# A change to a kernel

A Trainium2 kernel in raw Bass. Each change is traced through the code before it is run; then its result is given, and at the end why.

## The inputs

The reference program's inputs, by name, type and shape:

~~~text
x: float32 [8, 256, 128]
itok_B_0_7: int32 [8]
itok_B_0_3: int32 [8]
L0_cond_wi: float32 [512, 128]
L0_cond_wo: float32 [128, 512]
L0_cond_common_wi_a: float32 [16, 128]
L0_cond_common_wi_b: float32 [512, 16]
L0_cond_common_wo_a: float32 [16, 512]
L0_cond_common_wo_b: float32 [128, 16]
L0_cond_experts_wi_a: float32 [8, 16, 128]
L0_cond_experts_wi_b: float32 [8, 512, 16]
L0_cond_experts_wo_a: float32 [8, 16, 512]
L0_cond_experts_wo_b: float32 [8, 128, 16]
L0_ffn_Wg: float32 [4, 128, 4]
L0_ffn_bg: float32 [4, 4]
L0_ffn_W1: float32 [4, 128, 512]
L0_ffn_b1: float32 [4, 512]
L0_ffn_W2: float32 [4, 512, 128]
L0_ffn_b2: float32 [4, 128]
L1_cond_lora_A: float32 [4, 16, 128]
L1_cond_lora_B: float32 [4, 128, 16]
L1_cond_lang_embed: float32 [4, 128]
L1_ffn_w1_w: float32 [512, 128]
L1_ffn_w1_s: float32 [512]
L1_ffn_w2_w: float32 [512, 128]
L1_ffn_w2_s: float32 [512]
L1_ffn_h1_w: float32 [512, 512]
L1_ffn_h1_s: float32 [512]
L1_ffn_h2_w: float32 [512, 512]
L1_ffn_h2_s: float32 [512]
L1_ffn_w3_w: float32 [128, 512]
L1_ffn_w3_s: float32 [128]
~~~

## The kernel

This version passes the check below. Parts that the changes do not touch are left out, as marked.

~~~python
from contextlib import ExitStack
import concourse.bass as bass
from concourse import mybir
ACT = mybir.ActivationFunctionType
ALU = mybir.AluOpType
AX_X = mybir.AxisListType.X
F32 = mybir.dt.float32
F32R = mybir.dt.float32r
I32 = mybir.dt.int32
P = 128
BATCHES, SEQ, D = 8, 256, 128
TOKENS = BATCHES * SEQ
CHUNK = 512
CHUNKS = TOKENS // CHUNK
PER_CHUNK = CHUNK // SEQ
F = 512
FC = F // P
RANK = 16
LORA_EXPERTS, LANGS = 8, 4
COND_ALPHA = 2.0
EXPERTS, ROUNDS = 4, 4
STEPS = CHUNKS * EXPERTS
SQ = 32
BLOCKS = CHUNK // SQ
AHEAD = 4
LORA_W = D + F
SCRATCH = 6
MERGE_GROUPS = (((0, 0), (1, 0)),
# ... lines 29 to 34 left out
MERGED = tuple(m for group in MERGE_GROUPS for m in group)
MERGE_BANKS = (6, 7, 4, 5, 2, 3, 6, 7, 5, 6, 7, 5, 6, 7, 5, 6)
SUMS = ((0, 0), (1, 0), (0, 1), (1, 1), (2, 0), (3, 0), (2, 1), (3, 1), (4, 0), (4, 1), (5, 0), (7, 0), (6,
        0), (6, 1), (7, 1), (5, 1))
HIGHS = ((0, 0), (1, 0), (0, 1), (1, 1), (2, 0), (2, 1), (3, 1), (4, 0), (3, 0), (4, 1), (5, 0), (6, 0), (7,
         0), (5, 1), (6, 1), (7, 1))
LOWS = ((1, 0), (0, 1), (1, 1), (2, 0), (3, 0), (2, 1), (4, 0), (4, 1), (3, 1), (5, 0), (6, 0), (7, 0), (5,
        1), (6, 1), (7, 1))
MOE_ORDER = (0, 4, 1, 5, 2, 6, 3, 7)
FFN_PIECES = 3 + 2 * FC
WARM, KEEP_WARM = 13, 2
RING = 9
PREP = 3
PREP_AT = (2, 6, 10)
LATE = FFN_PIECES - PREP * (ROUNDS - 1)
MOE_PIECES = 2 * EXPERTS * F // F
V_B1, V_B2, V_S1, V_S2, V_H1, V_H2, V_S3, V_WG = 0, 16, 20, 24, 28, 32, 36, 37
V_N = V_WG + ROUNDS * EXPERTS
MERGES = 2 * BATCHES + 2
Y_COND = BATCHES
Y_MOE = Y_COND + ROUNDS * STEPS
ADD0 = 2
ADD_MOE = ADD0 + ROUNDS * STEPS
LO_MOE = 2 * ROUNDS * STEPS
Z_ALL = 2 * CHUNKS
GATE_OPS = 16
CONSTS = 5 + EXPERTS
GATE_HALF = 10
GATED, H1, H2, W3, PROJECT, MIXTURE = range(6)
FFN_UNITS = ([(GATED, 0, 0), (GATED, 0, 1), (MIXTURE, CHUNKS - 1, 0), (GATED, 0, 2), (GATED, 0, 3)]
# ... lines 65 to 71 left out
FFN_STAGES = ([(GATED, c) for c in range(CHUNKS - 1)] + [(PROJECT, CHUNKS - 1), (GATED, CHUNKS - 1)]
              + [(H1, c) for c in range(CHUNKS)] + [(H2, 0)]
              + [u for c in range(1, CHUNKS) for u in [(H2, c), (W3, c - 1)]] + [(W3, CHUNKS - 1)])
LAST_STAGE = (H2, CHUNKS - 1)
SLOTS = 5
def hidden_at(kind, c):
    return CHUNKS * kind + c
def wide_at(kind, c):
    return CHUNKS * (kind - H1) + c
def adaln_ffn(nc, x_t, batch_ids, cond_base, lora_all, lang_lora, lang_embed,
              moe_w, vecs, gate_bias, ffn_w, out_t):
    ctx = ExitStack()
    with ctx:
        def sb(name, shape, dt):
            return ctx.enter_context(nc.sbuf_tensor(name, shape, dt))
        def sem(name):
            return ctx.enter_context(nc.semaphore(name))
        x0 = sb("x0", [P, CHUNKS, CHUNK], F32)
        cur = sb("cur", [P, CHUNKS, CHUNK], F32)
        xhi = sb("xhi", [P, CHUNKS, CHUNK], F32R)
        xlo = sb("xlo", [P, CHUNKS, CHUNK], F32R)
        moe_hi = sb("moe_hi", [P, 2, EXPERTS * F], F32R)
        moe_lo = sb("moe_lo", [P, 2, EXPERTS * F], F32R)
        ffn_hi = sb("ffn_hi", [P, FFN_PIECES, F], F32R)
        ffn_lo = sb("ffn_lo", [P, FFN_PIECES, F], F32R)
        lang_hi = sb("lang_hi", [P, BATCHES, D], F32R)
        lang_lo = sb("lang_lo", [P, BATCHES, D], F32R)
        hid_hi = sb("hid_hi", [P, 2, FC, CHUNK], F32R)
        hid_lo = sb("hid_lo", [P, 2, FC, CHUNK], F32R)
# ... lines 101 to 108 left out
        low_any = sb("low_any", [P, 1], F32)
        emb = sb("emb", [P, BATCHES], F32)
        gbias = sb("gbias", [SQ, ROUNDS * EXPERTS], F32)
        wg_raw = sb("wg_raw", [P, ROUNDS, SQ], F32)
        wg = sb("wg", [P, ROUNDS, SQ], F32R)
        wg_now = sb("wg_now", [P, SQ], F32R)
        ids = sb("ids", [1, 2 * BATCHES], I32)
# ... lines 116 to 128 left out
        cw_dram = nc.dram_tensor("cw_dram", [2, EXPERTS * CHUNK], F32).ap()
# ... lines 130 to 138 left out
        bank = ctx.enter_context(nc.psum_tensor("bank", [P, 8, CHUNK], F32))
        COND, SPARE, GATE, LAST = 4, 6, 7, 3
# ... lines 141 to 160 left out
        y_done = sem("y_done")
        prod_done = sem("prod_done")
        add_done = sem("add_done")
        res_done = sem("res_done")
# ... lines 165 to 170 left out
        low_max_done, low_any_done = sem("low_max_done"), sem("low_any_done")
        proj_done, z_hi = sem("proj_done"), sem("z_hi")
        evac_done = sem("evac_done")
        gated_done, silu_done = sem("gated_done"), sem("silu_done")
# ... lines 175 to 179 left out
        def lora_rows(b, kind):
            first = 2 * RANK * (2 * (b % 2) + kind)
            return slice(first, first + 2 * RANK)
        def merged(b, kind):
            j = SUMS.index((b, kind)) % SCRATCH
            if j < 2:
                return prod[:, j, :]
            if j < 4:
                return stage[:, 4 * LORA_W + 8 * D + (j - 2) * F:4 * LORA_W + 8 * D + (j - 1) * F]
            return fifth[:] if j == 4 else act_out[:, 1, 1, :]
        def merge_bank(k):
            return MERGE_BANKS[k]
        def summed_in(at, k):
            return max([SUMS.index(MERGED[i]) + 1 for i in range(k) if merge_bank(i) == at], default=0)
        def lora_expert(queue, b):
            return queue.value_load(ids[0:1, b:b + 1], min_val=0, max_val=LORA_EXPERTS - 1)
        def expert_load(queue, b, e):
            queue.dma_start(lora[4 * RANK * (b % 2):4 * RANK * (b % 2 + 1), b // 2, :],
                            lora_all[bass.ds(e, 1), :, :].rearrange("e r n -> (e r) n")).then_inc(lora_in[b], 16)
        def lora_load(queue, b):
            expert_load(queue, b, lora_expert(queue, b))
        def first_load(queue, b):
            e = lora_expert(queue, b)
            for kind, arrived in enumerate((lora_in[b], first_out_in[b])):
                queue.dma_start(lora[lora_rows(b, kind), 0, :],
                                lora_all[bass.ds(e, 1), 2 * RANK * kind:2 * RANK * (kind + 1), :]
                                .rearrange("e r n -> (e r) n")).then_inc(arrived, 16)
        def x_load(queue, c):
            queue.dma_start(x0[:, c, :], x_t[:, c * CHUNK:(c + 1) * CHUNK]).then_inc(x_in[c], 16)
        def base_load(queue, kind):
            queue.dma_start(base[:, kind, :], cond_base[:, kind, :]).then_inc(base_in[kind], 16)
        def gate_bank(c):
            return SPARE + c % 2
        def gate_tile(c, at):
            return bank[0:SQ, gate_bank(c), at:at + BLOCKS * EXPERTS].rearrange("p (t e) -> p t e", e=EXPERTS)
        def gate_logit(c):
            return gate_tile(c, 0)
        def gate_beats(c):
            return bank[0:SQ, gate_bank(c), 64:320].rearrange("p (t i j) -> p t i j", i=EXPERTS, j=EXPERTS)
        def gate_wins(c):
            return gate_tile(c, 320)
        def gate_chosen(c):
            return gate_tile(c, 384)
        def gate_half(c):
            return gate_tile(c, 448)
        def gate_second(c):
            return bank[0:SQ, gate_bank(c), 0:BLOCKS]
        def lang_bank(half):
            return (COND + 1, SPARE)[half]
        def project_bank(c):
            return LAST if c == CHUNKS - 1 else SPARE
        def gated_bank(c, f):
            return (0, 2, 6, 4)[f] if c < CHUNKS - 1 else FC + 2 * (f % 2)
        def out_bank(c):
            return FC - 1 + FC * (c % 2)
        def out_parts(c):
            parts = 2 if c == CHUNKS - 1 else 1
            return [slice(i * CHUNK // parts, (i + 1) * CHUNK // parts) for i in range(parts)]
        def unsplit(t):
            return cw_all[:, t % 2, :, :] if t < CHUNKS else act_out[:].rearrange("p a b t -> p (a b) t")
        def l1_hidden(hidden, mixture, x, t):
            if t % SLOTS < 2:
                return hidden[:, t % SLOTS, :, :]
            return x if t % SLOTS == 4 else mixture[:, t % SLOTS - 2, :].rearrange("p (i t) -> p i t", t=CHUNK)
        def l1_hi(t):
            return l1_hidden(hid_hi, moe_hi, xhi, t)
        def l1_lo(t):
            return l1_hidden(hid_lo, moe_lo, xlo, t)
        def weight_piece(split, rnd, i):
            return split[:, bass.ds(PREP * rnd + i, 1), :].rearrange("p i f -> p (i f)")
        def raw_piece(rnd, i, last):
            if last:
                return ffn_raw[:, i, :]
            return ffn_raw[:, bass.ds(PREP * rnd + i, 1), :].rearrange("p i f -> p (i f)")
        def store_out(queue, c, t):
            queue.dma_start(out_t[:, c * CHUNK:(c + 1) * CHUNK][:, t], x0[:, c, t]).then_inc(out_done, 16)
        def batch_cols(b):
            return slice(SEQ * (b % PER_CHUNK), SEQ * (b % PER_CHUNK) + SEQ)
        @block.sync
        def _(sp):
            sp.dma_start(ids[:], batch_ids).then_inc(ids_in, 16)
            sp.dma_start(vec[:], vecs).then_inc(small_in, 16)
            sp.dma_start(gbias[:], gate_bias.to_broadcast([SQ, ROUNDS * EXPERTS])).then_inc(small_in, 16)
            sp.wait_ge(ids_in, 16)
            first_load(sp, 0)
# ... lines 265 to 275 left out
            for b in range(BATCHES):
                e = sp.value_load(ids[0:1, BATCHES + b:BATCHES + b + 1], min_val=0, max_val=LANGS - 1)
                sp.dma_start(lang_f[b // 4][:, b % 4, :],
                             lang_lora[bass.ds(e, 1), :, :].rearrange("e r n -> (e r) n")).then_inc(lang_in, 16)
                sp.dma_start(emb[:, b:b + 1],
                             lang_embed[bass.ds(e, 1), :].rearrange("e d -> d e")).then_inc(lang_in, 16)
            def store_gate(slot, turned, read, stored):
                sp.wait_ge(cw_turned, turned)
                if read is not None:
                    sp.wait_ge(cw_ready[slot], read)
                sp.dma_start(cw_dram[slot:slot + 1, :].rearrange("s (e t) -> (s e) t", t=CHUNK),
                             cw_row[0:EXPERTS, :])\
                  .then_inc(cw_stored, 16)
                sp.wait_ge(cw_stored, stored)
            def broadcast_gate(slot):
                sp.dma_start(cw_all[:, slot, :, :].rearrange("p e t -> p (e t)"),
                             cw_dram[slot:slot + 1, :].to_broadcast([P, EXPERTS * CHUNK])).then_inc(cw_ready[slot], 16)
            for slot in range(2):
                store_gate(slot, slot + 1, None, 16 * slot + 16)
                sp.wait_ge(moe_lo_done, max(MOE_ORDER.index(EXPERTS * slot + e) for e in range(EXPERTS)) + 1)
                broadcast_gate(slot)
            with sp.Fori(1, ROUNDS * CHUNKS // 2) as pair:
                read = sp.to_reg(16 * pair)
                counts = [(sp.to_reg(2 * pair + slot + 1), sp.to_reg(32 * pair + 16 * slot + 16),
# ... lines 300 to 309 left out
        def _(pool):
# ... lines 311 to 319 left out
            def merged_low(b, kind):
                pool.wait_ge(mer_hi_done, HIGHS.index((b, kind)) + 1)
                pool.tensor_tensor(mer_lo[:, b % AHEAD, kind, :], merged(b, kind),
                                   mer_hi[:, b % AHEAD, kind, :].bitcast(F32), ALU.subtract).then_inc(mer_lo_done, 1)
            def x0_low(c):
                pool.wait_ge(x0_hi, c + 1)
                pool.tensor_tensor(xlo[:, c, :], x0[:, c, :], xhi[:, c, :].bitcast(F32), ALU.subtract)\
                    .then_inc(x0_split[c], 1)
            def moe_low(i):
                piece = slice((i % EXPERTS) * F, (i % EXPERTS + 1) * F)
                pool.wait_ge(moe_hi_done, MOE_ORDER.index(i) + 1)
                pool.tensor_tensor(moe_lo[:, i // EXPERTS, piece], moe_raw[:, i // EXPERTS, piece],
                                   moe_hi[:, i // EXPERTS, piece].bitcast(F32), ALU.subtract)\
                    .then_inc(moe_lo_done, 1)
# ... lines 334 to 357 left out
            def mixture_add(rnd, s, last):
                n, c, e = STEPS * rnd + s, s // EXPERTS, s % EXPERTS
                if e == EXPERTS - 1:
                    return
                pool.wait_ge(prod_done, n + 1)
                pool.wait_ge(add_done, ADD0 + n)
                if last and e == 0:
                    pool.tensor_tensor(cur[:, c, :], cur[:, c, :], x0[:, c, :], ALU.add).then_inc(res_done, 1)
                    pool.wait_ge(res_done, c + 1)
                pool.tensor_tensor(cur[:, c, :], cur[:, c, :], prod[:, s % 2, :], ALU.add).then_inc(add_done, 1)
# ... lines 368 to 374 left out
            pool.dma_start(ffn_raw, ffn_w[:, 0:RING, :]).then_inc(ffn_in[0], 16)
            with pool.Fori(0, ROUNDS - 1) as rnd:
                for s in range(STEPS):
                    mixture_add(rnd, s, False)
            pool.wait_ge(ffn_lo_done, LATE)
            pool.dma_start(ffn_raw[:, 0:LATE, :], ffn_w[:, RING:FFN_PIECES, :]).then_inc(ffn_in[1], 16)
            for s in range(STEPS):
                mixture_add(ROUNDS - 1, s, True)
                if s == PREP_AT[LATE - 1] + 1:
                    pool.wait_ge(low_max_done, FFN_PIECES + 1)
                    pool.partition_all_reduce(low_any[:], low_row[:], P, bass.bass_isa.ReduceOp.max).then_inc(low_any_done, 1)
            for c in range(CHUNKS):
# ... lines 387 to 391 left out
                if c == 0:
                    pool.wait_ge(xhi_done, CHUNKS * ROUNDS)
                    pool.tensor_tensor(xlo[:, CHUNKS - 1, :], cur[:, CHUNKS - 1, :],
                                       xhi[:, CHUNKS - 1, :].bitcast(F32), ALU.subtract).then_inc(xs_done, 1)
        @block.tensor
        def _(pe):
            def product(out, w_hi, w_lo, r_hi, r_lo, start, stop):
                pe.matmul(out, w_hi, r_hi, start=start, stop=False)
                mm = pe.matmul(out, w_hi, r_lo, start=False, stop=stop and w_lo is None)
                if w_lo is None:
                    return mm
                return pe.matmul(out, w_lo, r_hi, start=False, stop=stop)
            def merge_group(j):
# ... lines 405 to 409 left out
                for b in sorted({b for b, kind in group}):
                    pe.wait_ge(first_out_in[b] if j == 1 else lora_in[b], 16)
                for fc in range(FC):
                    for i, (b, kind) in enumerate(group):
# ... lines 414 to 417 left out
                        elif kind == 1:
                            mm = pe.matmul(bank[:, at, fc * D:(fc + 1) * D], factors[:, fc * P:(fc + 1) * P],
                                           factors[:, F:F + D], start=True, stop=True)
                            if fc == FC - 1:
                                mm.then_inc(merge_done, 1)
            def merge_lang():
                pe.wait_ge(merge_free, summed_in(lang_bank(0), len(MERGED)))
                pe.wait_ge(cw_done, 1)
                pe.wait_ge(lang_in, 32 * BATCHES)
                for j in range(4):
                    for half in range(2):
                        factors = lang_f[half][:, j, :]
                        mm = pe.matmul(bank[:, lang_bank(half), j * D:(j + 1) * D], factors[:, 0:D], factors[:, D:2 * D],
                                       start=True, stop=True)
                        if j == 3:
                            mm.then_inc(merge_done, 1)
            def first_logits(c):
                if c == 0:
                    pe.wait_ge(wg_done, 1)
                pe.wait_ge(xs_done, c + 1)
                pe.wait_ge(merge_free, summed_in(gate_bank(c), len(MERGED)))
                logits(c, gate_bank(c))
            def cond_hidden(b):
                if b == 0:
                    pe.wait_ge(first_lo_done, 1)
                else:
                    pe.wait_ge(mer_lo_done, LOWS.index((b, 0)) + 1)
                pe.wait_ge(x0_split[b // PER_CHUNK], 1)
                if b < 2:
                    free = max(summed_in(2 * b + i, len(MERGED)) for i in range(2))
                    if free:
                        pe.wait_ge(merge_free, free)
                else:
                    pe.wait_ge(relu_lo, b - 1)
                cols = batch_cols(b)
                for f in range(FC):
                    w = slice(f * P, (f + 1) * P)
                    mm = product(bank[:, 2 * (b % 2) + f // 2, (f % 2) * SEQ:(f % 2 + 1) * SEQ],
                                 mer_hi[:, b % AHEAD, 0, w], mer_lo[:, b % AHEAD, 0, w],
                                 xhi[:, b // PER_CHUNK, cols], xlo[:, b // PER_CHUNK, cols], True, True)
                mm.then_inc(cond_h_done, 1)
            def cond_out(b):
                c = b // PER_CHUNK
                pe.wait_ge(mer_lo_done, LOWS.index((b, 1)) + 1)
                pe.wait_ge(relu_lo, b + 1)
                if b == 0:
                    pe.wait_ge(merge_free, summed_in(COND, len(MERGED)))
                elif b % PER_CHUNK == 0:
                    pe.wait_ge(xs_done, c)
                for fc in range(FC):
                    w = slice(fc * D, (fc + 1) * D)
                    r = slice((fc % 2) * SEQ, (fc % 2 + 1) * SEQ)
                    mm = product(bank[:, COND, batch_cols(b)], mer_hi[:, b % AHEAD, 1, w], mer_lo[:, b % AHEAD, 1, w],
                                 hid_hi[:, b % 2, fc // 2, r], hid_lo[:, b % 2, fc // 2, r], fc == 0, fc == FC - 1)
                mm.then_inc(y_done, 1)
            def warm(count):
                for i in range(count):
                    pe.matmul(bank[:, 0, 0:P], blank[:], blank[:], start=True, stop=True)
            def logits(c, at):
                pe.matmul(bank[0:SQ, at, :], wg_now[:], xhi[:, c, :], start=True, stop=False)
                pe.matmul(bank[0:SQ, at, :], wg_now[:], xlo[:, c, :], start=False, stop=True).then_inc(logit_done, 1)
            def expert_in(n, s, rnd, pieces=range(FC)):
                c, e = s // EXPERTS, s % EXPERTS
                if e == 0:
                    pe.wait_ge(xs_done, CHUNKS * rnd + c + 1)
                for f in pieces:
# ... lines 484 to 486 left out
                    if f == 0 and 0 < s < EXPERTS and not isinstance(rnd, int):
                        pe.wait_ge(moe_lo_done, MOE_ORDER.index(e) + 1)
                    if s != 0 or not isinstance(rnd, int) or rnd:
                        pe.wait_ge(g_done, FC * n + f - 3)
                    w = slice(e * F + f * P, e * F + (f + 1) * P)
                    product(bank[:, f, :], moe_hi[:, 0, w], moe_lo[:, 0, w], xhi[:, c, :], xlo[:, c, :],
                            True, True).then_inc(h_done, 1)
            def expert_out(n, s):
                e = s % EXPERTS
                if isinstance(n, int) or s >= 2:
                    pe.wait_ge(prod_done, n - 1)
                else:
                    pe.wait_ge(add_done, n + 1)
                if s < EXPERTS and not isinstance(n, int):
                    pe.wait_ge(moe_lo_done, MOE_ORDER.index(EXPERTS + e) + 1)
                for fc in range(FC):
                    if fc % 2 == 0:
                        pe.wait_ge(lo_done, 2 * n + fc // 2 + 1)
                    w = slice(e * F + fc * D, e * F + (fc + 1) * D)
                    mm = product(bank[:, 4 + s % 2, :], moe_hi[:, 1, w], moe_lo[:, 1, w],
                                 hid_hi[:, s % 2, fc, :], hid_lo[:, s % 2, fc, :], fc == 0, fc == FC - 1)
                mm.then_inc(y_done, 1)
            def project(c):
                pe.wait_ge(xs_done, CHUNKS * ROUNDS + c + 1)
                if c == 0:
                    pe.wait_ge(cw_done, CHUNKS * ROUNDS - 1)
                elif c < CHUNKS - 1:
                    pe.wait_ge(evac_done, 2 * c)
                else:
                    pe.wait_ge(unit_done, FC * (c - 1) + LAST // 2 + 1)
                for j in range(PER_CHUNK):
                    b, t = PER_CHUNK * c + j, slice(j * SEQ, (j + 1) * SEQ)
                    mm = product(bank[:, project_bank(c), t], lang_hi[:, b, :], lang_lo[:, b, :], xhi[:, c, t], xlo[:, c, t],
                                 True, True)
                mm.then_inc(proj_done, 1)
            def round_steps(rnd, last):
                for s in range(STEPS):
                    n = STEPS * rnd + s
                    if s < STEPS - 1:
                        expert_in(n + 1, s + 1, rnd)
                    elif not last:
                        expert_in(n + 1, 0, rnd + 1)
                    if s % EXPERTS == 1:
                        k = s // EXPERTS + 2
                        if k < CHUNKS or not last:
                            if k == 2:
                                pe.wait_ge(merge_free, MERGES)
                            if k == CHUNKS:
                                pe.wait_ge(wg_done, rnd + 2)
                            pe.wait_ge(xs_done, CHUNKS * (rnd + k // CHUNKS) + k % CHUNKS + 1)
                            pe.wait_ge(cw_done, CHUNKS * rnd + k - 1)
                            logits(k % CHUNKS, gate_bank(k))
                        if last and s > 1:
                            project(s // EXPERTS - 1)
                    if last and s == STEPS - 1:
                        return
                    if last and s == STEPS - 2:
                        pe.wait_ge(low_any_done, 1)
                        pe.reg_load(inexact, low_any[0:1, 0:1].bitcast(I32))
                    expert_out(n, s)
            inexact = pe.alloc_register("inexact")
            pe.wait_ge(const_done, 1)
            warm(WARM)
            merge_group(0)
            merge_group(1)
# ... lines 552 to 559 left out
            merge_group(5)
            cond_out(1)
            cond_hidden(3)
            cond_hidden(4)
            merge_group(6)
            cond_out(2)
            cond_out(3)
            first_logits(0)
            cond_hidden(5)
            cond_hidden(6)
            cond_out(4)
            cond_out(5)
            first_logits(1)
            cond_hidden(7)
            expert_in(0, 0, 0, (0,))
            expert_in(0, 0, 0, (1,))
            cond_out(6)
            expert_in(0, 0, 0, (2,))
            cond_out(7)
            merge_lang()
            expert_in(0, 0, 0, (3,))
            with pe.Fori(0, ROUNDS - 1) as rnd:
                round_steps(rnd, False)
            round_steps(ROUNDS - 1, True)
            def gated(c, f, w_lo):
                at = gated_bank(c, f)
                if c == 0:
                    if f == 0:
                        pe.wait_ge(evac_done, Z_ALL - 2)
                    if f < 2:
                        pe.wait_ge(g_done, FC * (ROUNDS * STEPS - 1) + 2 * f + 2)
                    elif f == 3:
                        pe.wait_ge(prod_done, ROUNDS * STEPS)
                elif c < CHUNKS - 1:
                    pe.wait_ge(unit_done, FC * (c - 1) + f + 1)
                else:
                    if f == 0:
                        pe.wait_ge(evac_done, Z_ALL)
                    pe.wait_ge(unit_done, FC * c if f == 0 else FC * c - 1 if f == 1 else FC * c + f - 1)
                w = slice(f * P, (f + 1) * P)
                product(bank[:, at, :], ffn_hi[:, 0, w], w_lo and ffn_lo[:, 0, w], xhi[:, c, :], xlo[:, c, :], True, True)
                product(bank[:, at + 1, :], ffn_hi[:, 1, w], w_lo and ffn_lo[:, 1, w], xhi[:, c, :], xlo[:, c, :],
                        True, True).then_inc(gated_done, 1)
            def contract(out, piece, w, t, w_lo, part=slice(0, CHUNK)):
                for i in range(FC):
                    if i % 2 == 0:
                        pe.wait_ge(low_done[i // 2], t + 1)
                    elif i == FC - 1 and t == hidden_at(*LAST_STAGE):
                        pe.wait_ge(low_done[1], t + 2)
                    at, cols = piece(i, w)
                    mm = product(out, ffn_hi[:, at, cols], w_lo and ffn_lo[:, at, cols],
                                 l1_hi(t)[:, i, part], l1_lo(t)[:, i, part],
                                 i == 0, i == FC - 1)
                return mm
            def wide(kind, c, o, w_lo):
                at = wide_at(kind, c)
                if at == 0:
                    pe.wait_ge(unit_done, FC * (CHUNKS - 2) + o // 2 + 1)
                    if o == LAST:
                        pe.wait_ge(evac_done, Z_ALL)
                elif at == 1:
                    pe.wait_ge(unit_done, FC * (CHUNKS - 1) + 2 + o // 2 + 1)
                else:
                    pe.wait_ge(gelu_done, FC * (at - 2) + o + 1)
                    if o == FC - 1 and kind == H2 and c >= 2:
                        pe.wait_ge(evac_done, Z_ALL + c - 1)
                first = 2 + FC * (kind - H1)
                contract(bank[:, o + FC * (at % 2), :], lambda i, w: (first + i, w), slice(o * P, (o + 1) * P),
                         hidden_at(kind - 1, c), w_lo).then_inc(o_done, 1)
            def narrow(c, w_lo):
                pe.wait_ge(gelu_done, FC * wide_at(H2, c) + FC)
                for i, part in enumerate(out_parts(c)):
                    contract(bank[:, out_bank(c) - i, part], lambda i, w: (FFN_PIECES - 1, slice(i * P, (i + 1) * P)), None,
                             hidden_at(H2, c), w_lo, part).then_inc(y_done, 1)
            def ffn(w_lo):
                for kind, c, i in FFN_UNITS:
                    if kind == PROJECT:
                        project(c)
                    elif kind == MIXTURE:
                        expert_out(ROUNDS * STEPS - 1, STEPS - 1)
                    elif kind == GATED:
                        gated(c, i, w_lo)
                    elif kind == W3:
                        narrow(c, w_lo)
                    else:
                        wide(kind, c, i, w_lo)
            with pe.If_eq(inexact, 0):
# ... lines 647 to 650 left out
        def _(act):
            def merged_high(b, kind):
                act.wait_ge(merge_free, SUMS.index((b, kind)) + 1)
                if b >= AHEAD:
                    act.wait_ge(cond_h_done if kind == 0 else y_done, b - AHEAD + 1)
                act.activation(mer_hi[:, b % AHEAD, kind, :], merged(b, kind), ACT.Copy).then_inc(mer_hi_done, 1)
            def lang_high(half):
                act.wait_ge(merge_done, 2 * BATCHES + half + 1)
                act.activation(lang_hi[:, 4 * half:4 * half + 4, :].rearrange("p b d -> p (b d)"),
                               bank[:, lang_bank(half), :], ACT.Copy).then_inc(mer_hi_done, 1)
            def tanh_gate(q):
                act.wait_ge(gate_step, GATE_OPS * q + GATE_OPS)
                act.activation(tanh_gap[:], half_gap[:], ACT.Tanh).then_inc(tanh_done, 1)
            def gelu(n, s, f):
                e = s % EXPERTS
                act.wait_ge(h_done, FC * n + f + 1)
                act.activation(act_out[:, f // 2, f % 2, :], bank[:, f, :], ACT.Gelu_apprx_tanh,
                               bias=vec[:, V_B1 + e * FC + f:V_B1 + e * FC + f + 1]).then_inc(g_done, 1)
            def hidden_high(n, s, pr):
                act.wait_ge(g_done, FC * n + 2 * pr + 2)
                act.activation(hid_hi[:, s % 2, 2 * pr:2 * pr + 2, :], act_out[:, pr, :, :], ACT.Copy)\
                   .then_inc(hi_done, 1)
            def first_gelu(f):
                if f == 0:
                    act.wait_ge(small_in, 32)
                if f == FC - 1:
                    act.wait_ge(mer_lo_done, max(LOWS.index(m) for m in SUMS[SCRATCH - 1::SCRATCH]) + 1)
                gelu(0, 0, f)
            def first_high(pr):
                if pr == 0:
                    act.wait_ge(y_done, Y_COND)
                hidden_high(0, 0, pr)
            def hidden(n, s):
                for f in range(FC):
                    if f % 2 == 0:
                        act.wait_ge(lo_done, 2 * n + f // 2 - 1)
                    gelu(n, s, f)
                    if f == 1:
                        act.wait_ge(y_done, n + Y_COND - 1)
                    if f % 2 == 1:
                        hidden_high(n, s, f // 2)
            def project_high(c):
                act.wait_ge(proj_done, c + 1)
                for j in range(PER_CHUNK):
                    b, t = PER_CHUNK * c + j, slice(j * SEQ, (j + 1) * SEQ)
                    act.activation(xhi[:, c, t], bank[:, project_bank(c), t], ACT.Identity, bias=emb[:, b:b + 1])\
                       .then_inc(z_hi, 1)
            def round_steps(rnd, last):
                for s in range(STEPS):
                    n = STEPS * rnd + s
                    c = s // EXPERTS
                    if s < STEPS - 1:
                        hidden(n + 1, s + 1)
                    elif not last:
                        hidden(n + 1, 0)
                    if s % EXPERTS == 0 and not (last and c == CHUNKS - 1):
                        tanh_gate(CHUNKS * rnd + c + 1)
                    if last and s % EXPERTS == 1 and s > 1:
                        project_high(c - 1)
                    if s in PREP_AT[:LATE if last else PREP]:
                        i = PREP_AT.index(s)
                        act.wait_ge(ffn_in[1 if last else 0], 16)
                        act.activation(weight_piece(ffn_hi, rnd, i), raw_piece(rnd, i, last), ACT.Copy)\
                           .then_inc(ffn_hi_done, 1)
            def relu_high(b):
                act.wait_ge(cond_h_done, b + 1)
                if b >= 2:
                    act.wait_ge(y_done, b - 1)
                act.activation(hid_hi[:, b % 2, 0:2, :], bank[:, 2 * (b % 2):2 * (b % 2) + 2, :], ACT.Relu)\
                   .then_inc(relu_hi, 1)
            def x0_high(c):
                act.wait_ge(x_in[c], 16)
                act.activation(xhi[:, c, :], x0[:, c, :], ACT.Copy).then_inc(x0_hi, 1)
            def conditioned_high(c):
                act.wait_ge(y_done, PER_CHUNK * (c + 1))
                act.activation(xhi[:, c, :], bank[:, COND, :], ACT.Copy).then_inc(cond_xhi, 1)
            def conditioned_copy(c):
                if c >= CHUNKS - 2:
                    act.wait_ge(merge_free, 2 * BATCHES)
                act.activation(cur[:, c, :], bank[:, COND, :], ACT.Copy).then_inc(cond_cur, 1)
            def moe_high(i):
                piece = slice((i % EXPERTS) * F, (i % EXPERTS + 1) * F)
                act.wait_ge(moe_in[i // 2], 16)
                act.activation(moe_hi[:, i // EXPERTS, piece], moe_raw[:, i // EXPERTS, piece], ACT.Copy)\
                   .then_inc(moe_hi_done, 1)
# ... lines 736 to 795 left out
            first_high(1)
            with act.Fori(0, ROUNDS - 1) as rnd:
                round_steps(rnd, False)
            round_steps(ROUNDS - 1, True)
            def high(t, pr, done, count):
                if pr == 0 and t < 2:
                    act.wait_ge(y_done, Y_MOE - 1 + t)
                act.wait_ge(done, count)
                act.activation(l1_hi(t)[:, 2 * pr:2 * pr + 2, :], unsplit(t)[:, 2 * pr:2 * pr + 2, :],
                               ACT.Copy)\
                   .then_inc(hi_done, 1)
            for kind, c in FFN_STAGES:
# ... lines 808 to 811 left out
                elif kind == GATED:
# ... lines 813 to 827 left out
                    if c >= 2:
                        done = c if c == CHUNKS - 1 else c - 1
                        high(hidden_at(kind, done), 1, unit_done, FC * done + FC)
                elif kind < W3:
                    t, at, v = hidden_at(kind, c), wide_at(kind, c), V_H1 if kind == H1 else V_H2
                    for o in range(FC):
                        act.wait_ge(o_done, FC * at + o + 1)
# ... lines 835 to 847 left out
        def _(dve):
            def x0_low(c):
                dve.wait_ge(x0_hi, c + 1)
                dve.tensor_tensor(xlo[:, c, :], x0[:, c, :], xhi[:, c, :].bitcast(F32), ALU.subtract)\
                   .then_inc(x0_split[c], 1)
            def merged_sum(b, kind):
                i = SUMS.index((b, kind))
                if i == min(SUMS.index((a, kind)) for a in range(BATCHES)):
                    dve.wait_ge(base_in[kind], 16)
                dve.wait_ge(merge_done, MERGED.index((b, kind)) + 1)
                if i >= SCRATCH:
                    if SUMS[i - SCRATCH] in LOWS:
                        dve.wait_ge(mer_lo_done, LOWS.index(SUMS[i - SCRATCH]) + 1)
                    else:
                        dve.wait_ge(first_lo_done, 1)
                dve.scalar_tensor_tensor(merged(b, kind), bank[:, merge_bank(MERGED.index((b, kind))), :], COND_ALPHA,
                                         base[:, kind, :], ALU.mult, ALU.add).then_inc(merge_free, 1)
            def first_low():
                dve.wait_ge(mer_hi_done, HIGHS.index((0, 0)) + 1)
                dve.tensor_tensor(mer_lo[:, 0, 0, :], merged(0, 0), mer_hi[:, 0, 0, :].bitcast(F32), ALU.subtract)\
                   .then_inc(first_lo_done, 1)
            def lang_lows(half):
                dve.wait_ge(mer_hi_done, 2 * BATCHES + half + 1)
                pick = slice(4 * half, 4 * half + 4)
                dve.tensor_tensor(lang_lo[:, pick, :].rearrange("p b d -> p (b d)"), bank[:, lang_bank(half), :],
                                  lang_hi[:, pick, :].rearrange("p b d -> p (b d)").bitcast(F32),
                                  ALU.subtract).then_inc(merge_free, 1)
            def conditioned_low(c):
                dve.wait_ge(cond_xhi, c + 1)
                dve.wait_ge(cond_cur, c + 1)
                dve.tensor_tensor(xlo[:, c, :], bank[:, COND, :], xhi[:, c, :].bitcast(F32), ALU.subtract)\
                   .then_inc(xs_done, 1)
            def gate_logits(c, rnd):
# ... lines 881 to 909 left out
            def gate_choice(c, rnd):
                at = GATE_OPS * (CHUNKS * rnd + c) + GATE_HALF
                dve.wait_ge(gate_step, at)
                dve.tensor_tensor(gate_wins(c), gate_wins(c), losses[:], ALU.subtract).then_inc(gate_step, 1)
                dve.wait_ge(gate_step, at + 1)
                dve.tensor_tensor(gate_chosen(c), gate_wins(c), need[:].unsqueeze(1).to_broadcast([SQ, BLOCKS, EXPERTS]),
                                  ALU.is_ge).then_inc(gate_step, 1)
            def gate_gap(c, rnd):
                at = GATE_OPS * (CHUNKS * rnd + c) + GATE_HALF
                dve.wait_ge(gate_step, at + 2)
                dve.tensor_tensor(below_ch[:], below[:], gate_chosen(c), ALU.mult).then_inc(gate_step, 1)
                dve.tensor_scalar(gate_half(c), gate_chosen(c), 0.5, None, ALU.mult).then_inc(gate_step, 1)
                dve.wait_ge(gate_step, at + 3)
                dve.tensor_reduce(gate_second(c), below_ch[:], AX_X, ALU.add).then_inc(gate_step, 1)
                dve.wait_ge(gate_step, at + 5)
                dve.scalar_tensor_tensor(half_gap[:], gate_second(c).unsqueeze(2).to_broadcast([SQ, BLOCKS, EXPERTS]),
                                         -0.5, below[:], ALU.mult, ALU.add).then_inc(gate_step, 1)
            def gate_weights(c, rnd, first=False):
                q = CHUNKS * rnd + c
                dve.wait_ge(tanh_done, q + 1)
                dve.scalar_tensor_tensor(cw_tok[:, :, 0:EXPERTS], tanh_gap[:], 1.0, gate_half(c),
                                         ALU.add, ALU.mult).then_inc(cw_done, 1)
                dve.wait_ge(cw_done, q + 1)
                if not first:
                    dve.wait_ge(cw_stored, 16 * q)
                dve.transpose(cw_row[:], cw_tok[:].rearrange("p t r -> p (t r)")).then_inc(cw_turned, 1)
            def hidden_low(n, s, pairs=range(2)):
                for pr in pairs:
                    dve.wait_ge(hi_done, 2 * n + pr + 1)
                    dve.tensor_tensor(hid_lo[:, s % 2, 2 * pr:2 * pr + 2, :], act_out[:, pr, :, :],
                                      hid_hi[:, s % 2, 2 * pr:2 * pr + 2, :].bitcast(F32), ALU.subtract)\
                       .then_inc(lo_done, 1)
            def mixture_sum(rnd, s):
                n, c, e = STEPS * rnd + s, s // EXPERTS, s % EXPERTS
                if e == 0:
                    dve.wait_ge(cw_ready[c % 2], 16 * (2 * rnd + c // 2 + 1))
                dve.wait_ge(y_done, Y_COND + n + 1)
                dve.wait_ge(add_done, n + 1)
                dve.scalar_tensor_tensor(prod[:, s % 2, :], bank[:, 4 + s % 2, :], vec[:, V_B2 + e:V_B2 + e + 1],
                                         cw_all[:, c % 2, e, :], ALU.add, ALU.mult).then_inc(prod_done, 1)
                if e == EXPERTS - 1:
                    dve.wait_ge(prod_done, n + 1)
                    dve.wait_ge(add_done, ADD0 + n)
                    dve.tensor_tensor(cur[:, c, :], cur[:, c, :], prod[:, s % 2, :], ALU.add).then_inc(add_done, 1)
            def round_steps(rnd, last):
                for s in range(STEPS):
                    n, c, e = STEPS * rnd + s, s // EXPERTS, s % EXPERTS
                    if e == 1 and not (last and c == CHUNKS - 1):
                        gate_weights((c + 1) % CHUNKS, rnd + (c + 1) // CHUNKS)
                    if s < STEPS - 1:
                        hidden_low(n + 1, s + 1)
                    elif not last:
                        hidden_low(n + 1, 0)
                    if last and e == 1 and c >= 1:
                        project_low(c - 1)
                    if last and s == STEPS - 1:
                        return
                    mixture_sum(rnd, s)
                    if e == 1 and not (last and c >= CHUNKS - 2):
                        gate_logits((c + 2) % CHUNKS, rnd + (c + 2) // CHUNKS)
                        gate_order((c + 2) % CHUNKS, rnd + (c + 2) // CHUNKS)
                    elif e == 2 and not (last and c >= CHUNKS - 2):
                        gate_choice((c + 2) % CHUNKS, rnd + (c + 2) // CHUNKS)
                        gate_gap((c + 2) % CHUNKS, rnd + (c + 2) // CHUNKS)
                    if s == EXPERTS + 2 and not last:
                        dve.tensor_copy(wg_now[:], wg[:, bass.ds(rnd + 1, 1), :].rearrange("p r e -> p (r e)"))\
                           .then_inc(wg_done, 1)
                    if s in PREP_AT[:LATE if last else PREP]:
                        weight_low(rnd, PREP_AT.index(s), last)
                    if last and s == PREP_AT[LATE - 1] + 1:
                        dve.wait_ge(low_max_done, FFN_PIECES)
                        dve.tensor_reduce(low_row[:], low_max[:], AX_X, ALU.max).then_inc(low_max_done, 1)
                    if e == EXPERTS - 1:
                        split_cur(rnd, c)
            def weight_low(rnd, i, last):
                p = PREP * rnd + i
                dve.wait_ge(ffn_hi_done, p + 1)
                dve.tensor_tensor(weight_piece(ffn_lo, rnd, i), raw_piece(rnd, i, last),
                                  weight_piece(ffn_hi, rnd, i).bitcast(F32), ALU.subtract).then_inc(ffn_lo_done, 1)
                dve.wait_ge(ffn_lo_done, p + 1)
                dve.tensor_reduce(low_max[:, bass.ds(p, 1)], weight_piece(ffn_lo, rnd, i).bitcast(F32), AX_X, ALU.max,
                                  apply_absolute_value=True).then_inc(low_max_done, 1)
            def cur_high(rnd, c):
                dve.wait_ge(add_done, ADD0 + STEPS * rnd + EXPERTS * c + EXPERTS)
                dve.tensor_copy(xhi[:, c, :], cur[:, c, :]).then_inc(xhi_done, 1)
            def split_cur(rnd, c):
                cur_high(rnd, c)
                dve.wait_ge(xhi_done, CHUNKS * rnd + c + 1)
                dve.tensor_tensor(xlo[:, c, :], cur[:, c, :], xhi[:, c, :].bitcast(F32), ALU.subtract)\
                   .then_inc(xs_done, 1)
            def project_low(c):
                dve.wait_ge(z_hi, PER_CHUNK * c + PER_CHUNK)
                for j in range(PER_CHUNK):
                    b, t = PER_CHUNK * c + j, slice(j * SEQ, (j + 1) * SEQ)
                    dve.scalar_tensor_tensor(xlo[:, c, t], bank[:, project_bank(c), t], emb[:, b:b + 1],
                                             xhi[:, c, t].bitcast(F32), ALU.add, ALU.subtract).then_inc(evac_done, 1)
            def split_gate():
                dve.wait_ge(const_done, 2)
                dve.wait_ge(small_in, 32)
                dve.tensor_copy(wg_raw[:, :, 0:EXPERTS], vec[:, V_WG:V_N].rearrange("p (r e) -> p r e", e=EXPERTS))\
                   .then_inc(wg_step, 1)
                dve.wait_ge(wg_step, 1)
                dve.tensor_copy(wg[:], wg_raw[:]).then_inc(wg_step, 1)
                dve.wait_ge(wg_step, 2)
                dve.tensor_tensor(wg[:, :, EXPERTS:2 * EXPERTS], wg_raw[:, :, 0:EXPERTS],
                                  wg[:, :, 0:EXPERTS].bitcast(F32), ALU.subtract).then_inc(wg_step, 1)
                dve.wait_ge(wg_step, 3)
                dve.tensor_copy(wg_now[:], wg[:, 0, :]).then_inc(wg_done, 1)
            def relu_low(b):
                dve.wait_ge(relu_hi, b + 1)
                dve.scalar_tensor_tensor(hid_lo[:, b % 2, 0:2, :], bank[:, 2 * (b % 2):2 * (b % 2) + 2, :], 0.0,
                                         hid_hi[:, b % 2, 0:2, :].bitcast(F32), ALU.max, ALU.subtract)\
                   .then_inc(relu_lo, 1)
            split_gate()
            x0_low(0)
            merged_sum(0, 0)
            merged_sum(1, 0)
            first_low()
            merged_sum(0, 1)
            merged_sum(1, 1)
            merged_sum(2, 0)
            merged_sum(3, 0)
            merged_sum(2, 1)
            merged_sum(3, 1)
            relu_low(0)
            merged_sum(4, 0)
            merged_sum(4, 1)
# ... lines 1037 to 1056 left out
            gate_gap(0, 0)
            relu_low(7)
            gate_logits(1, 0)
            gate_weights(0, 0, True)
            gate_order(1, 0)
            gate_choice(1, 0)
            gate_gap(1, 0)
            hidden_low(0, 0, (0,))
            conditioned_low(3)
            hidden_low(0, 0, (1,))
            lang_lows(0)
            lang_lows(1)
            with dve.Fori(0, ROUNDS - 1) as rnd:
                round_steps(rnd, False)
            round_steps(ROUNDS - 1, True)
            def stage_low(t, pr):
                dve.wait_ge(hi_done, LO_MOE + 2 * t + pr + 1)
                dve.tensor_tensor(l1_lo(t)[:, 2 * pr:2 * pr + 2, :], unsplit(t)[:, 2 * pr:2 * pr + 2, :],
                                  l1_hi(t)[:, 2 * pr:2 * pr + 2, :].bitcast(F32), ALU.subtract)\
                   .then_inc(low_done[pr], 1)
            for kind, c in FFN_STAGES:
                if kind == PROJECT:
                    project_low(c)
                elif kind == W3:
                    for i, t in enumerate(out_parts(c)):
                        dve.wait_ge(y_done, Y_MOE + c + 1 + i)
                        dve.scalar_tensor_tensor(x0[:, c, t], bank[:, out_bank(c) - i, t], vec[:, V_S3:V_S3 + 1],
                                                 cur[:, c, t], ALU.mult, ALU.add).then_inc(evac_done, 1)
                else:
                    t = hidden_at(kind, c)
                    if kind == GATED:
                        for f in range(FC):
                            if f == 2 and c == 1:
                                stage_low(t - 1, 1)
                            dve.wait_ge(silu_done, FC * c + f + 1)
                            if c >= 2 and f % 2 == 0:
                                dve.wait_ge(low_done[f // 2], t - 1)
                            dve.scalar_tensor_tensor(unsplit(t)[:, f, :], bank[:, gated_bank(c, f) + 1, :],
                                                     vec[:, V_S2 + f:V_S2 + f + 1], silu[:, f, :],
                                                     ALU.mult, ALU.mult).then_inc(unit_done, 1)
                            if c == 0 and f == 1:
                                mixture_sum(ROUNDS - 1, STEPS - 1)
                            if c == CHUNKS - 1 and f == 1:
                                stage_low(t - 1, 1)
                        if c == 0:
                            cur_high(ROUNDS - 1, CHUNKS - 1)
                        elif c >= 2:
                            stage_low(t if c == CHUNKS - 1 else t - 1, 1)
                    elif (kind, c) == LAST_STAGE:
                        stage_low(t, 0)
                        for o in range(2, FC):
                            dve.wait_ge(hi_done, LO_MOE + 2 * t + o)
                            dve.tensor_tensor(l1_lo(t)[:, o, :], unsplit(t)[:, o, :], l1_hi(t)[:, o, :].bitcast(F32),
                                              ALU.subtract).then_inc(low_done[1], 1)
                    else:
                        for pr in range(2):
                            stage_low(t, pr)
def kernel(**inputs):
    import numpy as np
    import concourse.bacc as bacc
    from concourse.bass_utils import run_bass_kernel_spmd
    a = {k: np.asarray(v) for k, v in inputs.items()}
    def down(w):
        return w.T.reshape(-1, P, w.shape[0]).transpose(1, 0, 2)
    def cols(v):
        return v.reshape(-1, P).T
    def factors(ia, ib, oa, ob):
        return np.stack([np.concatenate([ia, np.swapaxes(ib, -1, -2)], axis=-1),
                         np.concatenate([oa, np.swapaxes(ob, -1, -2)], axis=-1)], axis=-3)
# ... lines 1126 to 1128 left out
    arrays = {
# ... lines 1130 to 1138 left out
        "vecs": np.concatenate([cols(a[f + "b1"]), cols(a[f + "b2"]), cols(a[g + "w1_s"]), cols(a[g + "w2_s"]),
                                cols(a[g + "h1_s"]), cols(a[g + "h2_s"]), cols(a[g + "w3_s"]),
                                a[f + "Wg"].transpose(1, 0, 2).reshape(P, ROUNDS * EXPERTS)], axis=1),
        "gate_bias": a[f + "bg"].reshape(1, ROUNDS * EXPERTS),
        "ffn_w": np.concatenate([a[g + "w1_w"].T[:, None, :], a[g + "w2_w"].T[:, None, :], down(a[g + "h1_w"]),
                                 down(a[g + "h2_w"]), down(a[g + "w3_w"]).reshape(P, 1, F)], axis=1),
# ... lines 1145 to 1147 left out
    args = [nc.dram_tensor(k, v.shape, mybir.dt.from_np(v.dtype), kind="ExternalInput").ap()
            for k, v in arrays.items()]
    out = nc.dram_tensor("out_t", (P, TOKENS), F32, kind="ExternalOutput").ap()
# ... lines 1151 to 1154 left out
~~~

## The check

Each version is built for the chip and then run in the instruction-level simulator with its race detector on. The run must end, and the outputs must be finite and agree with the reference within bounds. A version can fail by a data race, a semaphore race, a deadlock, NaN or inf, wrong values, a read of memory that it has not written, or a refusal by the build. The simulator fills memory that was never written with NaN and refuses most reads of bytes that still belong to an earlier tile.

## Change 1, to the kernel above

~~~diff
--- before.py
+++ after.py
@@ -226,8 +226,8 @@
             return bank[0:SQ, gate_bank(c), 0:BLOCKS]
         def lang_bank(half):
             return (COND + 1, SPARE)[half]
-        def project_bank(c):
-            return LAST if c == CHUNKS - 1 else SPARE
+        def project_bank(c, j):
+            return LAST - j if c == CHUNKS - 1 else SPARE
         def gated_bank(c, f):
             return (0, 2, 6, 4)[f] if c < CHUNKS - 1 else FC + 2 * (f % 2)
         def out_bank(c):
@@ -516,7 +516,7 @@
                     pe.wait_ge(unit_done, FC * (c - 1) + LAST // 2 + 1)
                 for j in range(PER_CHUNK):
                     b, t = PER_CHUNK * c + j, slice(j * SEQ, (j + 1) * SEQ)
-                    mm = product(bank[:, project_bank(c), t], lang_hi[:, b, :], lang_lo[:, b, :], xhi[:, c, t], xlo[:, c, t],
+                    mm = product(bank[:, project_bank(c, j), t], lang_hi[:, b, :], lang_lo[:, b, :], xhi[:, c, t], xlo[:, c, t],
                                  True, True)
                 mm.then_inc(proj_done, 1)
             def round_steps(rnd, last):
@@ -589,7 +589,7 @@
                     if f < 2:
                         pe.wait_ge(g_done, FC * (ROUNDS * STEPS - 1) + 2 * f + 2)
                     elif f == 3:
-                        pe.wait_ge(prod_done, ROUNDS * STEPS)
+                        pe.wait_ge(prod_done, ROUNDS * STEPS - 1)
                 elif c < CHUNKS - 1:
                     pe.wait_ge(unit_done, FC * (c - 1) + f + 1)
                 else:
@@ -598,6 +598,8 @@
                     pe.wait_ge(unit_done, FC * c if f == 0 else FC * c - 1 if f == 1 else FC * c + f - 1)
                 w = slice(f * P, (f + 1) * P)
                 product(bank[:, at, :], ffn_hi[:, 0, w], w_lo and ffn_lo[:, 0, w], xhi[:, c, :], xlo[:, c, :], True, True)
+                if c == 0 and f == 3:
+                    pe.wait_ge(prod_done, ROUNDS * STEPS)
                 product(bank[:, at + 1, :], ffn_hi[:, 1, w], w_lo and ffn_lo[:, 1, w], xhi[:, c, :], xlo[:, c, :],
                         True, True).then_inc(gated_done, 1)
             def contract(out, piece, w, t, w_lo, part=slice(0, CHUNK)):
@@ -693,7 +695,7 @@
                 act.wait_ge(proj_done, c + 1)
                 for j in range(PER_CHUNK):
                     b, t = PER_CHUNK * c + j, slice(j * SEQ, (j + 1) * SEQ)
-                    act.activation(xhi[:, c, t], bank[:, project_bank(c), t], ACT.Identity, bias=emb[:, b:b + 1])\
+                    act.activation(xhi[:, c, t], bank[:, project_bank(c, j), t], ACT.Identity, bias=emb[:, b:b + 1])\
                        .then_inc(z_hi, 1)
             def round_steps(rnd, last):
                 for s in range(STEPS):
@@ -998,10 +1000,10 @@
                 dve.tensor_tensor(xlo[:, c, :], cur[:, c, :], xhi[:, c, :].bitcast(F32), ALU.subtract)\
                    .then_inc(xs_done, 1)
             def project_low(c):
-                dve.wait_ge(z_hi, PER_CHUNK * c + PER_CHUNK)
                 for j in range(PER_CHUNK):
                     b, t = PER_CHUNK * c + j, slice(j * SEQ, (j + 1) * SEQ)
-                    dve.scalar_tensor_tensor(xlo[:, c, t], bank[:, project_bank(c), t], emb[:, b:b + 1],
+                    dve.wait_ge(z_hi, b + 1 if c == CHUNKS - 1 else PER_CHUNK * c + PER_CHUNK)
+                    dve.scalar_tensor_tensor(xlo[:, c, t], bank[:, project_bank(c, j), t], emb[:, b:b + 1],
                                              xhi[:, c, t].bitcast(F32), ALU.add, ALU.subtract).then_inc(evac_done, 1)
             def split_gate():
                 dve.wait_ge(const_done, 2)
@@ -1086,8 +1088,8 @@
                     t = hidden_at(kind, c)
                     if kind == GATED:
                         for f in range(FC):
-                            if f == 2 and c == 1:
-                                stage_low(t - 1, 1)
+                            if f == 1 and c == 2:
+                                stage_low(t - 2, 1)
                             dve.wait_ge(silu_done, FC * c + f + 1)
                             if c >= 2 and f % 2 == 0:
                                 dve.wait_ge(low_done[f // 2], t - 1)
~~~

### Trace

1. The hunks, in order.
- `project_bank(c, j)` now returns `LAST - j` for c = 3: bank 3 for j = 0 and bank 2 for j = 1. Other chunks stay on bank 6.
- `project` (PE) and `project_high` (ACT) pass `j`.
- `gated` for c = 0, f = 3: the first wait becomes `prod_done` 63, and the wait for 64 moves between the two products (banks 4 and 5).
- `project_low` (DVE): the `z_hi` wait moves into the loop. For c = 3 it is `b + 1`, otherwise it is as before.
- GATED stage on DVE: `stage_low(t - 1, 1)` at c = 1, f = 2 becomes `stage_low(t - 2, 1)` at c = 2, f = 1.

2. Names. The printed callers of `project_bank` are `project`, `project_high` and `project_low`; all three pass `j`, which runs over `range(PER_CHUNK)` = 0, 1. The banks used are 3 and 2, with `t` 0:256 and then 256:512. Each product is 256 fp32 columns in one bank. All shapes are unchanged.

3. `gated(0, 3)`. `gated_bank(0, 3)` is 4, so the products write banks 4 and 5. Does bank 4 still have a reader at `prod_done` 63? `mixture_sum` for n reads `bank[:, 4 + s % 2, :]` and makes the count n + 1. Step n = 62 has s = 14 and reads bank 4, bringing `prod_done` to 63. Step n = 63 has s = 15 and reads bank 5, bringing it to 64. The first product therefore needs 63. The second sits behind the new wait for 64, and both products open with `start=True` in separate banks.

4. Progress at that wait. PE order is GATED 0,0; GATED 0,1; MIXTURE; GATED 0,2; GATED 0,3. DVE runs `mixture_sum(ROUNDS - 1, STEPS - 1)` after c = 0, f = 1. It needs the `y_done` of MIXTURE, already issued, and not the second product of GATED 0,3. The wait is met.

5. `z_hi` counts. ACT makes two increments per chunk in order c = 0, 1, 2, 3. For c = 3, b is 6 and then 7, so the waits are 7 and 8. Before chunk 3 the count is 6, so 7 means exactly that half 0 of chunk 3 is done. Only ACT increments `z_hi`, and ScalarE's queue is strict FIFO. For c = 0 the wait is 2 both times, as before.

6. Bank overlap between ACT and DVE. After 7, DVE reads bank 3 while ACT may read bank 2 for j = 1. The Trainium skill on PSUM says two engines on one bank and quadrant collide even when both read, and different banks do not. The split into two banks is what makes the earlier wait legal. For c < 3 both halves share bank 6, and the wait still demands both ACT reads.

7. SBUF in the same overlap. ACT writes `xhi[:, 3, 256:512]` while DVE reads `xhi[:, 3, 0:256]` and writes `xlo[:, 3, 0:256]`. The columns are disjoint. PE's reads of old `xhi` and `xlo` ended before `proj_done`, which sits on the last matmul; matmuls complete in program order, and ACT waits `proj_done` 4 before `z_hi` can move.

8. Bank 2 before the write. `project(3)` waits `unit_done` at 4·2 + 3//2 + 1 = 10. `gated_bank(2, 1)` is 2, so GATED 2,1 uses banks 2 and 3. Its DVE step reads bank 3 and makes `unit_done` 10 after `dve.wait_ge(silu_done, FC * c + f + 1)`, that is `silu_done` 10. The ACT step that reads the lower bank is in lines 813-827, left out, but the DVE step takes `silu[:, f, :]` from it. Count 10 therefore frees both banks, not only bank 3.

9. Bank 2 after the write. The next printed writer is `wide(H1, 0, 2)`, with `o + FC * (at % 2)` = 2. It waits `unit_done` 8 + 1 + 1 = 10, a count already met when `project(3)` starts. Only `o == LAST`, bank 3, waits `evac_done` for `Z_ALL` = 8. Can H1 (0, 2) overwrite bank 2 while ACT or DVE still reads the second projected half? The other guard is `gated(3, 0)`, which waits `evac_done` `Z_ALL`; if PE issues it before H1 (0, 2), the bank is free. PE follows `FFN_UNITS`, whose continuation at lines 65-71 is left out. `FFN_STAGES` puts GATED 3 before H1 on ACT and DVE, but PE's list may interleave differently.

10. What the printed lines suggest about that order. The explicit wait at `o == LAST` would be redundant if GATED 3,0 came first, which hints that some H1 units of chunk 0 run ahead of it. Yet `gated(3, 1)` also carries a redundant count: it waits 11 although f = 0 waits 12, if f = 0 is first. A redundant wait is therefore not proof of order. H1 (0, 0) and (0, 1) alone ahead would be harmless, as they use banks 0 and 1. The question stays open on the printed lines.

11. Moved `stage_low`. With t = c for GATED, the old call at c = 1 was `stage_low(0, 1)`; the new call at c = 2 is also `stage_low(0, 1)`. The call count and order stay 0, then 1 at the end of c = 2, then 2 inside c = 3, then 3. `low_done[1]` thus still counts stages in order.

12. Does chunk 2 overwrite its source first? `unsplit(0)` and `unsplit(2)` are both `cw_all[:, 0]`. `stage_low(0, 1)` reads pieces 2 and 3. At c = 2, f = 0 writes piece 0, the call follows before f = 1, and pieces 2 and 3 are written later. At f = 2 DVE waits `low_done[1]` at t - 1 = 1, which the call just raised. For c = 3, f = 2 the wait is 2, met by `stage_low(1, 1)`.

13. ACT's reads of those pieces. The moved call waits `hi_done` at LO_MOE + 2, so ACT's high part of stage 0 is done before f = 2 writes piece 2. Its output `hid_lo[:, 0, 2:4, :]` is slot 0; MIXTURE, with s = 15, reads slot 1, and slot 0 is next used by t = 5.

14. Could the later call block PE? `contract` for H1 on t = 0 waits `low_done[1]` 1. H1 (0, 0) already waits `unit_done` 9, made by DVE at c = 2, f = 0. The moved call comes directly after that and before the `silu_done` wait of f = 1, so it needs no later PE unit. The high part was available at c = 1 in the passing order. No cycle shows.

15. The `evac_done` total. `project_low` still makes two increments per chunk, so `Z_ALL` = 8 holds, as do the waits `Z_ALL + c - 1`.

16. Weighing. The `prod_done` split, the `z_hi` split and the moved subtraction all close. The riskiest access is H1 (0, 2) writing bank 2 with only `unit_done` 10 of its own. It closes if GATED 3,0, with `pe.wait_ge(evac_done, Z_ALL)`, precedes it on PE. Otherwise it is a PSUM race. No printed line puts H1 (0, 2) first, so the forecast leans to a pass, with a data race as the alternative.

Verdict before the run: it passes the check (chance of passing: 60 in 100).

### Result

The version passed the check. It also gave the right result on a Trainium2 chip.

## Why change 1 passed

A near version failed with a data race:

~~~text
PsumBankConflict: PSUM bank conflict (core 0): DVE READ(bank) and the earlier Activation READ(bank) both use PSUM bank 6, partitions 0-31, and nothing orders them: the earlier instruction is Activation instruction #410 and engine DVE is only synchronized with Activation instructions through #409.
Prior Instruction I-4297 : ACT Activation out=[dt.float32r@xhi_set+256:[[2048, 128], [1, 256]]] in=[dt.float32@bank_set+3328:[[4096, 128], [1, 256]], dt.float32@emb_set+1:[[8, 128], [1, 1]], 1, 0] func=ActivationFunctionType.Identity  update:S[z_hi]++1
[cut]
~~~

From that version to this one:

~~~diff
--- before.py
+++ after.py
@@ -227,6 +227,6 @@
         def lang_bank(half):
             return (COND + 1, SPARE)[half]
-        def project_bank(c):
-            return LAST if c == CHUNKS - 1 else SPARE
+        def project_bank(c, j):
+            return LAST - j if c == CHUNKS - 1 else SPARE
         def gated_bank(c, f):
             return (0, 2, 6, 4)[f] if c < CHUNKS - 1 else FC + 2 * (f % 2)
@@ -517,5 +517,5 @@
                 for j in range(PER_CHUNK):
                     b, t = PER_CHUNK * c + j, slice(j * SEQ, (j + 1) * SEQ)
-                    mm = product(bank[:, project_bank(c), t], lang_hi[:, b, :], lang_lo[:, b, :], xhi[:, c, t], xlo[:, c, t],
+                    mm = product(bank[:, project_bank(c, j), t], lang_hi[:, b, :], lang_lo[:, b, :], xhi[:, c, t], xlo[:, c, t],
                                  True, True)
                 mm.then_inc(proj_done, 1)
@@ -696,5 +696,5 @@
                 for j in range(PER_CHUNK):
                     b, t = PER_CHUNK * c + j, slice(j * SEQ, (j + 1) * SEQ)
-                    act.activation(xhi[:, c, t], bank[:, project_bank(c), t], ACT.Identity, bias=emb[:, b:b + 1])\
+                    act.activation(xhi[:, c, t], bank[:, project_bank(c, j), t], ACT.Identity, bias=emb[:, b:b + 1])\
                        .then_inc(z_hi, 1)
             def round_steps(rnd, last):
@@ -1003,6 +1003,6 @@
                 for j in range(PER_CHUNK):
                     b, t = PER_CHUNK * c + j, slice(j * SEQ, (j + 1) * SEQ)
-                    dve.wait_ge(z_hi, b + 1)
-                    dve.scalar_tensor_tensor(xlo[:, c, t], bank[:, project_bank(c), t], emb[:, b:b + 1],
+                    dve.wait_ge(z_hi, b + 1 if c == CHUNKS - 1 else PER_CHUNK * c + PER_CHUNK)
+                    dve.scalar_tensor_tensor(xlo[:, c, t], bank[:, project_bank(c, j), t], emb[:, b:b + 1],
                                              xhi[:, c, t].bitcast(F32), ALU.add, ALU.subtract).then_inc(evac_done, 1)
             def split_gate():
~~~

The place most easily broken is `project_low`, which now starts on half 0 while ACT may still be reading half 1. Two lines keep it right together. `return LAST - j if c == CHUNKS - 1 else SPARE` puts the halves of chunk 3 in banks 3 and 2, and `dve.wait_ge(z_hi, b + 1 if c == CHUNKS - 1 else PER_CHUNK * c + PER_CHUNK)` allows the early start only there.

The near version waited `b + 1` for every chunk with both halves in one bank. Its message shows the result: ACT reading `bank_set+3328` (bank 6, column 256) into `xhi_set+256`, with `emb_set+1`, so b = 1 of chunk 0, while a DVE read of bank 6 was ordered only through instruction #409, not #410. The DVE instruction is not named; it is likely the half for b = 0 in `project_low(0)`. Here chunk 0 waits for 2, and chunks 1 and 2 for 4 and 6.

The deciding rule, from the Trainium skill on PSUM and from the message, is that two engines must not touch one bank and quadrant at once, reads included, even at disjoint columns.

Bank 2 is free for `project(3)` because `unit_done` 10 follows the GATED 2,1 work in banks 2 and 3.

The trace in hindsight. The forecast was right. Steps 5 and 6 decided it: the counts 7 and 8 for chunk 3, the full-chunk wait for the others, and separate banks 3 and 2. Step 8 leans partly on the unprinted ACT step of lines 813-827. Step 9 left open whether H1 (0, 2) could write bank 2 behind `unit_done` 10 alone, since the rest of `FFN_UNITS` is not printed; the race-checked run reports no such conflict in the order built, so the doubt closes for the simulator, and the chip run gave the right result. Step 10 was a guess about that order and was kept as one.

To carry over. When a consumer on a second engine is released per half instead of per chunk, check that the halves lie in different PSUM banks for every chunk given the earlier release, because disjoint columns of one bank still conflict even between two reads.
